# Attention output buffer doubled by batch parity, softmax denominators inverted in place, and the cross-product selection matrix moved to its own staging input

A Trainium2 kernel in raw Bass, reviewed for correctness before it was run.

## The reference

~~~python
import numpy as np
import jax
import jax.numpy as jnp
def _softmax(x, axis=-1):
    return jax.nn.softmax(x, axis=axis)
def _gelu(x):
    return jax.nn.gelu(x, approximate=True)
def _silu(x):
    return jax.nn.silu(x)
def _sigmoid(x):
    return jax.nn.sigmoid(x)
def _layernorm(x, axis=-1, eps=1e-05):
    m = jnp.mean(x, axis=axis, keepdims=True)
    v = jnp.var(x, axis=axis, keepdims=True)
    return (x - m) / jnp.sqrt(v + eps)
def _scatter_add(tgt, idx, src, axis=0):
    return tgt.at[idx].add(src)
def _segment_sum(src, seg, n):
    return jax.ops.segment_sum(src, seg, n)
kernel_name = 'mk_early_fusion_d1_tok_img1024_r4_ef8edb'
def setup_inputs(seed: int=0):
    np.random.seed(seed)
    _w = jnp.asarray
    def _rec_inputs():
        import jax
        import jax.numpy as jnp
        _rk = jax.random.key(seed)
        x = -0.00016672 + 0.999947 * jax.random.normal(jax.random.fold_in(_rk, 1), (8, 3, 96, 96), jnp.float32)
        txt = -0.000312475 + 0.578156 * jax.random.normal(jax.random.fold_in(_rk, 2), (8, 128, 256), jnp.float32)
        return (x, txt)
    x, txt = _rec_inputs()
    def _L0_tok_setup():
        import jax, jax.numpy as jnp
        import numpy as np
        IMAGE_SIZE = 96
        PATCH = 16
        N_EMBD = 256
        C = 3
        N_PATCHES = (IMAGE_SIZE // PATCH) ** 2
        PATCH_DIM = C * PATCH * PATCH
        key = jax.random.key(seed)
        kx, kw, kb, kp = jax.random.split(key, 4)
        B = 64
        x = jax.random.normal(kx, (B, C, IMAGE_SIZE, IMAGE_SIZE), dtype=jnp.float32)
        bound = 1.0 / np.sqrt(PATCH_DIM)
        W = jax.random.uniform(kw, (N_EMBD, PATCH_DIM), minval=-bound, maxval=bound, dtype=jnp.float32)
        b = jax.random.uniform(kb, (N_EMBD,), minval=-bound, maxval=bound, dtype=jnp.float32)
        pos_embd = jax.random.normal(kp, (1, N_PATCHES, N_EMBD), dtype=jnp.float32) * 0.02
        return {'x': x, 'W': W, 'b': b, 'pos_embd': pos_embd}
    _L0_tok_all = _L0_tok_setup()
    _L0_tok_in = {k: v for k, v in _L0_tok_all.items() if k in ('W', 'b', 'pos_embd')}
    del _L0_tok_all
    def _L0_attn_setup():
        import jax, jax.numpy as jnp
        import numpy as np
        B, T, D, H = (2, 512, 256, 16)
        HD = D // H
        key = jax.random.key(seed)
        ks = jax.random.split(key, 9)
        w = lambda k, shp: jax.random.normal(k, shp, jnp.float32) * 0.02
        return {'x': jax.random.normal(ks[0], (B, T, D), jnp.float32), 'Wq': w(ks[1], (D, D)), 'bq': jnp.zeros((D,), jnp.float32), 'Wk': w(ks[2], (D, D)), 'bk': jnp.zeros((D,), jnp.float32), 'Wv': w(ks[3], (D, D)), 'bv': jnp.zeros((D,), jnp.float32), 'Wo': w(ks[4], (D, D)), 'bo': jnp.zeros((D,), jnp.float32), 'Wqs': w(ks[5], (3, HD)), 'bqs': jnp.zeros((3,), jnp.float32), 'Wks': w(ks[6], (3, HD)), 'bks': jnp.zeros((3,), jnp.float32), 'Wvs': w(ks[7], (3, HD)), 'bvs': jnp.zeros((3,), jnp.float32), 'temp': jnp.float32(1.0)}
    _L0_attn_all = _L0_attn_setup()
    _L0_attn_in = {k: v for k, v in _L0_attn_all.items() if k in ('Wq', 'bq', 'Wk', 'bk', 'Wv', 'bv', 'Wo', 'bo', 'Wqs', 'bqs', 'Wks', 'bks', 'Wvs', 'bvs', 'temp')}
    del _L0_attn_all
    def _L0_ffn_setup():
        import jax, jax.numpy as jnp
        import numpy as np
        D_MODEL = 256
        D_HIDDEN = 1024
        NUM_EXPERTS = 8
        B, T = (2, 512)
        key = jax.random.key(seed)
        ks = jax.random.split(key, 8)
        s = 0.02
        x = jax.random.normal(ks[0], (B, T, D_MODEL), dtype=jnp.float32)
        Wg = jax.random.normal(ks[1], (D_MODEL, NUM_EXPERTS), dtype=jnp.float32) * s
        bg = jnp.zeros((NUM_EXPERTS,), dtype=jnp.float32)
        W1 = jax.random.normal(ks[2], (NUM_EXPERTS, D_MODEL, D_HIDDEN), dtype=jnp.float32) * s
        b1 = jnp.zeros((NUM_EXPERTS, D_HIDDEN), dtype=jnp.float32)
        W2 = jax.random.normal(ks[3], (NUM_EXPERTS, D_HIDDEN, D_MODEL), dtype=jnp.float32) * s
        b2 = jnp.zeros((NUM_EXPERTS, D_MODEL), dtype=jnp.float32)
        return {'x': x, 'Wg': Wg, 'bg': bg, 'W1': W1, 'b1': b1, 'W2': W2, 'b2': b2}
    _L0_ffn_all = _L0_ffn_setup()
    _L0_ffn_in = {k: v for k, v in _L0_ffn_all.items() if k in ('Wg', 'bg', 'W1', 'b1', 'W2', 'b2')}
    del _L0_ffn_all
    return {'x': x, 'txt': txt, 'L0_tok_W': _L0_tok_in['W'], 'L0_tok_b': _L0_tok_in['b'], 'L0_tok_pos_embd': _L0_tok_in['pos_embd'], 'L0_attn_Wq': _L0_attn_in['Wq'], 'L0_attn_bq': _L0_attn_in['bq'], 'L0_attn_Wk': _L0_attn_in['Wk'], 'L0_attn_bk': _L0_attn_in['bk'], 'L0_attn_Wv': _L0_attn_in['Wv'], 'L0_attn_bv': _L0_attn_in['bv'], 'L0_attn_Wo': _L0_attn_in['Wo'], 'L0_attn_bo': _L0_attn_in['bo'], 'L0_attn_Wqs': _L0_attn_in['Wqs'], 'L0_attn_bqs': _L0_attn_in['bqs'], 'L0_attn_Wks': _L0_attn_in['Wks'], 'L0_attn_bks': _L0_attn_in['bks'], 'L0_attn_Wvs': _L0_attn_in['Wvs'], 'L0_attn_bvs': _L0_attn_in['bvs'], 'L0_attn_temp': _L0_attn_in['temp'], 'L0_ffn_Wg': _L0_ffn_in['Wg'], 'L0_ffn_bg': _L0_ffn_in['bg'], 'L0_ffn_W1': _L0_ffn_in['W1'], 'L0_ffn_b1': _L0_ffn_in['b1'], 'L0_ffn_W2': _L0_ffn_in['W2'], 'L0_ffn_b2': _L0_ffn_in['b2']}
def reference(x, txt, L0_tok_W, L0_tok_b, L0_tok_pos_embd, L0_attn_Wq, L0_attn_bq, L0_attn_Wk, L0_attn_bk, L0_attn_Wv, L0_attn_bv, L0_attn_Wo, L0_attn_bo, L0_attn_Wqs, L0_attn_bqs, L0_attn_Wks, L0_attn_bks, L0_attn_Wvs, L0_attn_bvs, L0_attn_temp, L0_ffn_Wg, L0_ffn_bg, L0_ffn_W1, L0_ffn_b1, L0_ffn_W2, L0_ffn_b2):
    import jax
    import jax.numpy as jnp
    def _L0_tok_ref(x, W, b, pos_embd):
        import jax, jax.numpy as jnp
        import numpy as np
        IMAGE_SIZE = 96
        PATCH = 16
        N_EMBD = 256
        C = 3
        N_PATCHES = (IMAGE_SIZE // PATCH) ** 2
        PATCH_DIM = C * PATCH * PATCH
        B, Cc, H, Wd = x.shape
        p = PATCH
        Hp, Wp = (H // p, Wd // p)
        patches = x.reshape(B, Cc, Hp, p, Wp, p)
        patches = patches.transpose(0, 2, 4, 1, 3, 5)
        patches = patches.reshape(B, Hp * Wp, Cc * p * p)
        out = jnp.einsum('bnd,ed->bne', patches, W) + b + pos_embd
        return out
    def _L0_attn_ref(x, Wq, bq, Wk, bk, Wv, bv, Wo, bo, Wqs, bqs, Wks, bks, Wvs, bvs, temp):
        import jax, jax.numpy as jnp
        import numpy as np
        B, T, D, H = (2, 512, 256, 16)
        HD = D // H
        Bx, Tx, Dx = x.shape
        split = lambda y: y.reshape(Bx, Tx, H, HD).transpose(0, 2, 1, 3)
        q = split(x @ Wq.T + bq)
        k = split(x @ Wk.T + bk)
        v = split(x @ Wv.T + bv)
        q_stp = q @ Wqs.T + bqs
        k3 = k @ Wks.T + bks
        v3 = v @ Wvs.T + bvs
        cross_kv = jnp.cross(k3, v3, axis=-1)
        scores = (jnp.einsum('bhqd,bhkd->bhqk', q, k) + jnp.einsum('bhqc,bhkc->bhqk', q_stp, cross_kv)) * temp
        attn = jax.nn.softmax(scores, axis=-1)
        out = jnp.einsum('bhqk,bhkd->bhqd', attn, v)
        out = out.transpose(0, 2, 1, 3).reshape(Bx, Tx, Dx)
        return out @ Wo.T + bo
    def _L0_ffn_ref(x, Wg, bg, W1, b1, W2, b2):
        import jax, jax.numpy as jnp
        import numpy as np
        D_MODEL = 256
        D_HIDDEN = 1024
        NUM_EXPERTS = 8
        B, T = (2, 512)
        gate_logits = jnp.einsum('btd,de->bte', x, Wg) + bg
        gate_scores = jax.nn.softmax(gate_logits, axis=-1)
        top1_idx = jnp.argmax(gate_scores, axis=-1)
        top1_mask = jax.nn.one_hot(top1_idx, NUM_EXPERTS, dtype=x.dtype)
        top1_weight = jnp.sum(gate_scores * top1_mask, axis=-1, keepdims=True)
        h = jax.nn.silu(jnp.einsum('btd,edh->bteh', x, W1) + b1)
        o = jnp.einsum('bteh,ehd->bted', h, W2) + b2
        y = jnp.sum(o * top1_mask[..., None], axis=2) * top1_weight
        return y
    h = _L0_tok_ref(x, L0_tok_W, L0_tok_b, L0_tok_pos_embd)
    h = jnp.concatenate([h, txt], axis=1)
    h = h + _L0_attn_ref(_layernorm(h, axis=-1), L0_attn_Wq, L0_attn_bq, L0_attn_Wk, L0_attn_bk, L0_attn_Wv, L0_attn_bv, L0_attn_Wo, L0_attn_bo, L0_attn_Wqs, L0_attn_bqs, L0_attn_Wks, L0_attn_bks, L0_attn_Wvs, L0_attn_bvs, L0_attn_temp)
    h = h + _L0_ffn_ref(_layernorm(h, axis=-1), L0_ffn_Wg, L0_ffn_bg, L0_ffn_W1, L0_ffn_b1, L0_ffn_W2, L0_ffn_b2)
    return h
_drawn_inputs = setup_inputs
def setup_inputs(seed=0):
    import zlib
    import numpy as np
    out = dict(_drawn_inputs(seed))
    spreads = {'L0_attn_bq': (0.0, 0.8),
     'L0_attn_bk': (0.0, 0.8),
     'L0_attn_bv': (0.0, 0.1),
     'L0_attn_bo': (0.0, 0.1),
     'L0_attn_bqs': (0.0, 0.8),
     'L0_attn_bks': (0.0, 0.8),
     'L0_attn_bvs': (0.0, 0.8),
     'L0_ffn_bg': (0.0, 0.314),
     'L0_ffn_b1': (0.0, 0.685),
     'L0_ffn_b2': (0.0, 0.1)}
    factors = {'L0_tok_b': 3.19,
     'L0_tok_pos_embd': 3.462,
     'L0_attn_Wq': 4.165,
     'L0_attn_Wk': 4.922,
     'L0_attn_Wv': 2.87,
     'L0_attn_Wqs': 8.0,
     'L0_attn_Wks': 8.0,
     'L0_attn_Wvs': 8.0}
    for name, (base, spread) in spreads.items():
        noise = np.random.default_rng([zlib.crc32(name.encode()), seed]).standard_normal(out[name].shape)
        drawn = base * np.exp(spread * noise) if base else spread * noise
        out[name] = jnp.asarray(drawn.astype(out[name].dtype))
    for name, factor in factors.items():
        out[name] = (out[name] * factor).astype(out[name].dtype)
    return out
~~~

## The kernel before

This version passed the check below.

Parts that the change does not touch are left out, as marked.

~~~python
from contextlib import ExitStack
import numpy as np
import concourse.bass as bass
from concourse import mybir
F32 = mybir.dt.float32
F32R = mybir.dt.float32r
I32 = mybir.dt.int32
ACT = mybir.ActivationFunctionType
ALU = mybir.AluOpType
AX = mybir.AxisListType
B, NIMG, NTXT, D, H, HD = 8, 36, 128, 256, 16, 16
PATCH, CH, IMG = 16, 3, 96
PD = CH * PATCH * PATCH
T = NIMG + NTXT
C = T // 2
NBLK = 2 * B
NTOK = B * T
E, HID = 8, 1024
P = 128
SLOTS = 128
TILES = (NTOK - E) // SLOTS + E
G = 4
DC = D // P
KC = PD // P
HC = HID // P
EB = 3
EPS = 1e-5
CONST = {}
SMALL = {}
def _columns(table, *items):
    at = 0
    for name, width in items:
        table[name] = (at, at + width)
        at += width
    return at
CONST_W = _columns(CONST, ("ident", P), ("before", P), ("iota", P), ("sel", G * P), ("restart", P),
                   ("tile_start", 32), ("full", P), ("tokid", NBLK), ("backward", E))
SMALL_W = _columns(SMALL, ("bq", 2), ("bk", 2), ("bv", 2), ("bk_rows", G), ("bqs_rows", 1),
                   ("bks_rows", 1), ("bvs_rows", 1), ("temp", 1), ("b1", E * HC), ("wg", DC * E))
def host_constants():
    c = np.zeros((P, CONST_W), np.float32)
    def put(name, value):
        a, b = CONST[name]
        c[:value.shape[0], a:b] = value.reshape(value.shape[0], b - a)
    put("ident", np.eye(P, dtype=np.float32))
    put("before", np.triu(np.ones((P, P), np.float32), 1))
    put("iota", np.tile(np.arange(P, dtype=np.float32), (P, 1)))
    sel = np.zeros((P, G, P), np.float32)
    for h in range(H):
        for k in range(3):
            row = 32 * (h % 4) + HD + k
            sel[3 * h + k, h // 4, row] = 1.0
            sel[64 + 3 * h + k, h // 4, row] = -1.0
    put("sel", sel)
    restart = np.ones((P, E, NBLK), np.float32)
    restart[:, :, 0] = 0.0
    put("restart", restart)
    put("tile_start", np.tile(SLOTS * np.arange(32, dtype=np.float32), (P, 1)))
    put("full", np.ones((P, P), np.float32))
    tok = C * np.arange(NBLK, dtype=np.float32)[None, :] + np.arange(P, dtype=np.float32)[:, None] - NTOK
    put("tokid", tok)
    put("backward", np.tile(E - np.arange(E, dtype=np.float32), (P, 1)))
    return c
def program(nc, patches, tok_wt, tok_b, pos3, txt, const, small, wq, wk, wv, wk_pad, wv_t, wo_t, wo_pad, mq, ma, mb,
            bo, bg, w1, w2, b2, out):
    x2_dram = nc.dram_tensor("normed_rows", [NTOK + 1, D], F32).ap()
    h2_dram = nc.dram_tensor("residual_rows", [NTOK + 1, D], F32).ap()
    out_rows = out.rearrange("b t d -> (b t) d")
    with ExitStack() as ctx:
        def sb(name, shape, dt=F32, scope=ctx):
            return scope.enter_context(nc.sbuf_tensor(name, shape, dt))
        def sem(name):
            return ctx.enter_context(nc.semaphore(name))
        pair01 = ctx.enter_context(nc.psum_tensor("bank01", [P, 2, 512], F32))
        pair23 = ctx.enter_context(nc.psum_tensor("bank23", [P, 2, 512], F32))
        bank = [pair01[:, 0, :], pair01[:, 1, :], pair23[:, 0, :], pair23[:, 1, :]]
        bank += [ctx.enter_context(nc.psum_tensor(f"bank{i}", [P, 512], F32)) for i in range(4, 8)]
        Hs = sb("Hs", [C, NBLK, D])
        cst = sb("cst", [P, CONST_W])
        sml = sb("sml", [P, SMALL_W])
        stats = sb("stats", [C, NBLK, 6])
        mv = sb("mv", [C, NBLK, 2])
        sd = sb("sd", [C, NBLK])
        rstd = sb("rstd", [C, NBLK])
        with ExitStack() as st:
            pat_s = sb("pat_s", [P, KC, B * NIMG], F32, st)
            tokw_s = sb("tokw_s", [P, KC, D], F32, st)
            pos_s = sb("pos_s", [EB * NIMG, D], F32, st)
            tokb_s = sb("tokb_s", [EB * NIMG, D], F32, st)
            emb = sb("emb", [EB * NIMG, 3, D], F32, st)
            wq_s = sb("wq_s", [P, 2, D], F32, st)
            wk_s = sb("wk_s", [P, 2, D], F32, st)
            wv_s = sb("wv_s", [P, 2, D], F32, st)
            wkp_s = sb("wkp_s", [P, DC, 512], F32, st)
            wvt_s = sb("wvt_s", [P, DC, D], F32, st)
            wot_s = sb("wot_s", [P, 2, D], F32, st)
            bv_cols = sb("bv_cols", [P, 2, C], F32, st)
            mq_s = sb("mq_s", [P, D], F32, st)
            ma_s = sb("ma_s", [P, 2, P], F32, st)
            mb_s = sb("mb_s", [P, 2, P], F32, st)
            bo_s = sb("bo_s", [C, D], F32, st)
        W1s = sb("W1s", [P, E, DC, HID])
        with ExitStack() as at:
            wqh, wql = (sb(n, [P, DC, 512], F32R, at) for n in ("wqh", "wql"))
            wkh, wkl = (sb(n, [P, DC, 512], F32R, at) for n in ("wkh", "wkl"))
            wch, wcl = (sb(n, [P, DC, 2, P], F32R, at) for n in ("wch", "wcl"))
            wvh, wvl = (sb(n, [P, DC, D], F32R, at) for n in ("wvh", "wvl"))
            wo_s = sb("wo_s", [P, G, D], F32, at)
            sel_r = sb("sel_r", [P, G, P], F32R, at)
            qbias = sb("qbias", [P, G], F32, at)
            cbias = sb("cbias", [P, 2], F32, at)
            obias = sb("obias", [C, D], F32, at)
            xhat = sb("xhat", [P, 2, D], F32, at)
            xth, xtl = (sb(n, [P, DC, T], F32R, at) for n in ("xth", "xtl"))
            crossa = sb("crossa", [P, T], F32, at)
            prod = sb("prod", [P, T], F32, at)
            prodh, prodl = (sb(n, [P, T], F32R, at) for n in ("prodh", "prodl"))
            qh, ql = (sb(n, [P, 2, G, T], F32R, at) for n in ("qh", "ql"))
            kh, kl = (sb(n, [P, G, T], F32R, at) for n in ("kh", "kl"))
            kbh, kbl = (sb(n, [P, 2, G, 4, T], F32R, at) for n in ("kbh", "kbl"))
            V = sb("V", [P, 2, 2, H, 32], F32, at)
            mx = sb("mx", [C, 8, 2, 2], F32, at)
            pr = sb("pr", [P, 4, 2, 2, T], F32, at)
            prt = sb("prt", [P, 4, 2, T], F32, at)
            den = sb("den", [P, T], F32, at)
            rden = sb("rden", [P, T], F32, at)
            AO = sb("AO", [P, G, T], F32, at)
        W2s = sb("W2s", [P, E, HC, D])
        X2 = sb("X2", [C, NBLK, D])
        x2t = sb("x2t", [P, 2, 4, C])
        bg_s = sb("bg_s", [C, E])
        b2_s = sb("b2_s", [P, E, D])
        lg = sb("lg", [C, NBLK, E])
        lgmax = sb("lgmax", [C, NBLK])
        ex = sb("ex", [C, NBLK, E])
        exsum = sb("exsum", [C, NBLK])
# ... lines 137 to 165 left out
        Y = sb("Y", [P, D])
        def con(name, rows=P):
            a, b = CONST[name]
            return cst[0:rows, a:b]
# ... lines 170 to 173 left out
        ld_pat, ld_const, ld_txt, ld_small, ld_w, ld_img = (sem(n) for n in (
            "ld_pat", "ld_const", "ld_txt", "ld_small", "ld_w", "ld_img"))
        ld_w1, ld_w2, ld_b2, rows_out = (sem(n) for n in ("ld_w1", "ld_w2", "ld_b2", "rows_out"))
        pads_zero = sem("pads_zero")
        emb_ps, emb_done, posb_done = sem("emb_ps"), sem("emb_done"), sem("posb_done")
        fold_ps = sem("fold_ps")
        stats_done, aggr_done, sd_done, rstd_done = (sem(n) for n in ("stats_done", "aggr_done", "sd_done", "rstd_done"))
        parts_hi, parts_done = sem("parts_hi"), sem("parts_done")
        xhat_ok = sem("xhat_ok")
        xt_ps, xth_ok, xtl_ok = sem("xt_ps"), sem("xth_ok"), sem("xtl_ok")
# ... lines 184 to 189 left out
        t_ps, prt_ok, pv_ps = sem("t_ps"), sem("prt_ok"), sem("pv_ps")
        den_ok, rden_ok, ao_ok = sem("den_ok"), sem("rden_ok"), sem("ao_ok")
        o_ps, hb_ok, h_ok = sem("o_ps"), sem("hb_ok"), sem("h_ok")
        dve_step, aggr1, v_zero, bv_spread = sem("dve_step"), sem("aggr1"), sem("v_zero"), sem("bv_spread")
        hot_ok, rank_ps, slots_hot, slots_ps, lgsub_ok, ex_ok = (sem(n) for n in (
            "hot_ok", "rank_ps", "slots_hot", "slots_ps", "lgsub_ok", "ex_ok"))
        x2_ok, g_ps, g_ok, lg_ps = sem("x2_ok"), sem("g_ps"), sem("g_ok"), sem("lg_ps")
        ids_ok, et_ok = sem("ids_ok"), sem("et_ok")
        gx_in, gh_in, sc_out = sem("gx_in"), sem("gh_in"), sem("sc_out")
        tx_ps, tx_ok, l1_ps, z_ok, zt_ps, silu_ok, b1_ok, l2_ps, y1_ok, y_ok = (sem(n) for n in (
            "tx_ps", "tx_ok", "l1_ps", "z_ok", "zt_ps", "silu_ok", "b1_ok", "l2_ps", "y1_ok", "y_ok"))
        NW = 11
        PARTS = [(0, 80), (80, C)]
        def first(b):
            return isinstance(b, int) and b == 0
        def few(b):
            return isinstance(b, int) and b < 2
        def piece_bank(pb, piece_):
            alone = {"x": 0, "cross": 1, "q0": 2, "q1": 3, "k0": 4, "k1": 5, "v": 7}
            shared = {"x": 6, "cross": 7, "q0": 6, "k0": 7, "k1": 6, "q1": 6, "v": 7}
            return bank[(alone if first(pb) else shared)[piece_]]
        def kb_count(b, u):
            return 64 * (b - u) + 128
        block = ctx.enter_context(nc.Block())
        @block.sync
        def _(sp):
            sp.dma_start(pat_s[:, :, :], patches.rearrange("(k p) n -> p k n", p=P)).then_inc(ld_pat, 16)
            sp.dma_start(tokw_s[:, :, :], tok_wt.rearrange("(k p) e -> p k e", p=P)).then_inc(ld_pat, 16)
            sp.dma_start(pos_s[:, :], pos3).then_inc(ld_pat, 16)
            sp.dma_start(tokb_s[:, :], tok_b.partition_broadcast(EB * NIMG)).then_inc(ld_pat, 16)
            for a, b in ((NIMG, 68), (68, C)):
                sp.dma_start(Hs[a:b, 0:NBLK:2, :],
                             txt[:, a - NIMG:b - NIMG, :].rearrange("b p d -> p b d")).then_inc(ld_txt, 16)
            for a, b in PARTS:
                sp.dma_start(Hs[a:b, 1:NBLK:2, :],
                             txt[:, C - NIMG + a:C - NIMG + b, :].rearrange("b p d -> p b d")).then_inc(ld_txt, 16)
            sp.dma_start(cst[:, :], const).then_inc(ld_const, 16)
            sp.dma_start(sml[:, :], small).then_inc(ld_small, 16)
            for dst, src in ((wq_s, wq), (wk_s, wk), (wv_s, wv)):
                sp.dma_start(dst[:, :, :], src.rearrange("(k p) e -> p k e", p=P)).then_inc(ld_w, 16)
            for dst, src in ((wkp_s, wk_pad), (wvt_s, wv_t), (wot_s, wo_t)):
                sp.dma_start(dst[:, :, :], src.rearrange("(k p) e -> p k e", p=P)).then_inc(ld_w, 16)
            sp.dma_start(wo_s[:, :, :], wo_pad.rearrange("(k p) e -> p k e", p=P)).then_inc(ld_w, 16)
            sp.dma_start(mq_s[:, :], mq).then_inc(ld_w, 16)
            sp.dma_start(ma_s[:, :, :], ma).then_inc(ld_w, 16)
            sp.dma_start(mb_s[:, :, :], mb).then_inc(ld_w, 16)
            sp.dma_start(bo_s[:, :], bo.partition_broadcast(C)).then_inc(ld_w, 16)
            for b in range(B):
                m, k = b // EB, b % EB
                if k == 0:
                    sp.wait_ge(emb_done, m + 1)
                sp.dma_start(Hs[0:NIMG, 2 * b, :], emb[NIMG * k:NIMG * (k + 1), m, :]).then_inc(ld_img, 16)
            def k_blocks(pb, u):
                sp.wait_ge(kh_ok, 2 * pb + 2)
                for j in range(4):
                    sp.dma_start(kbh[32 * j:32 * j + 32, u, :, j, :].bitcast(F32),
                                 kh[32 * j:32 * j + 32, :, :].bitcast(F32)).then_inc(kb_ok[u], 16)
# ... lines 247 to 275 left out
        def _(pe):
            mm = nc.tensor.matmul
            pe.wait_ge(ld_pat, 64)
            for m in range(3):
# ... lines 280 to 283 left out
                last.then_inc(emb_ps, 1)
            pe.wait_ge(ld_w, 16 * NW)
            pe.wait_ge(ld_small, 16)
            for d in range(DC):
# ... lines 288 to 301 left out
            for i in range(2):
                last = mm(bank[7][0:C, 0:D], bv_cols[:, i, :], wot_s[:, i, :], start=(i == 0), stop=(i == 1))
            last.then_inc(fold_ps, 1)
            def passes(out_ap, w_hi, w_lo, x_hi, x_lo, more=False):
                terms = [(w, x, d) for w, x in ((w_hi, x_hi), (w_lo, x_hi), (w_hi, x_lo)) for d in range(DC)]
                for n, (w, x, d) in enumerate(terms):
                    last = mm(out_ap, w(d), x(d), start=(n == 0), stop=(not more and n == len(terms) - 1))
                return last
            def turn_x(pb):
                pe.wait_ge(xhat_ok, pb + 1)
                if not few(pb):
                    pe.wait_ge(ql_ok, 2 * pb)
                for c in range(2):
                    for d in range(DC):
                        last = nc.tensor.transpose(piece_bank(pb, "x")[:, P * (2 * d + c):P * (2 * d + c) + P],
                                                   xhat[:, c, P * d:P * d + P], ident)
                last.then_inc(xt_ps, 1)
            def cross_operands(pb):
                pe.wait_ge(xtl_ok, pb + 1)
                if not first(pb):
                    pe.wait_ge(v_ok, pb)
                for x in range(2):
                    last = passes(piece_bank(pb, "cross")[:, T * x:T * x + T], lambda d: wch[:, d, x, :], lambda d: wcl[:, d, x, :],
                                  lambda d: xth[:, d, :], lambda d: xtl[:, d, :])
                last.then_inc(cr_ps, 1)
            def out_projection(ob):
                pe.wait_ge(ao_ok, G * ob + G)
                if isinstance(ob, int) and ob == B - 1:
                    pe.wait_ge(h_ok, B - 1)
                elif isinstance(ob, int) and ob == B - 2:
                    pe.wait_ge(v_ok, B)
                else:
                    pe.wait_ge(kl_ok, 2 * ob + 5)
                for c in range(2):
                    for g in range(G):
                        last = mm(bank[7][0:C, D * c:D * c + D], AO[:, g, C * c:C * c + C], wo_s[:, g, :],
                                  start=(g == 0), stop=(g == G - 1))
                last.then_inc(o_ps, 1)
            def q_groups(pb, half):
                if half == 1 and not first(pb):
                    pe.wait_ge(kl_ok, 2 * pb + 2)
                for x in range(2):
                    g = 2 * half + x
                    last = passes(piece_bank(pb, f"q{half}")[:, T * x:T * x + T], lambda d: wqh[:, d, P * g:P * g + P],
                                  lambda d: wql[:, d, P * g:P * g + P], lambda d: xth[:, d, :], lambda d: xtl[:, d, :])
                last.then_inc(q_ps, 1)
            def k_groups(pb, half):
                if half == 1 and not first(pb):
                    pe.wait_ge(ql_ok, 2 * pb + 1)
                if half == 0:
                    pe.wait_ge(prods_ok, pb + 1)
                for x in range(2):
                    g = 2 * half + x
                    o = piece_bank(pb, f"k{half}")[:, T * x:T * x + T]
                    passes(o, lambda d: wkh[:, d, P * g:P * g + P], lambda d: wkl[:, d, P * g:P * g + P],
                           lambda d: xth[:, d, :], lambda d: xtl[:, d, :], more=True)
                    mm(o, sel_r[:, g, :], prodh[:, :], start=False, stop=False)
                    last = mm(o, sel_r[:, g, :], prodl[:, :], start=False, stop=True)
                last.then_inc(k_ps, 1)
            def v_rows(pb):
                if not few(pb):
                    pe.wait_ge(h_ok, pb - 1)
                for c in range(2):
                    last = passes(piece_bank(pb, "v")[0:C, D * c:D * c + D], lambda d: xth[:, d, C * c:C * c + C],
                                  lambda d: xtl[:, d, C * c:C * c + C], lambda d: wvh[:, d, :], lambda d: wvl[:, d, :])
                last.then_inc(v_ps, 1)
            def piece(k, pb):
                if k == 0:
                    turn_x(pb)
                elif k == 1:
                    cross_operands(pb)
                elif k == 2:
                    q_groups(pb, 0)
                elif k in (3, 4):
                    k_groups(pb, k - 3)
                elif k == 5:
                    if not few(pb):
                        out_projection(pb - 2)
                elif k == 6:
                    q_groups(pb, 1)
                else:
                    v_rows(pb)
            def scores(b, u, p):
                if p == 0:
                    pe.wait_ge(kb_ok[u], kb_count(b, u))
                if not (isinstance(b, int) and b == 0 and p == 0):
                    pe.wait_ge(sub_ok, 8 * b + p)
                g, j = p // 2, 2 * (p % 2)
                for c in range(2):
                    for n, (q, kb) in enumerate(((qh, kbh), (ql, kbh), (qh, kbl))):
                        last = mm(bank[c][0:C, 0:2 * T], q[:, u, g, C * c:C * c + C], kb[:, u, g, j:j + 2, :],
                                  start=(n == 0), stop=(n == 2))
                last.then_inc(s_ps, 1)
            def turn_probs(b, p):
                pe.wait_ge(exp_ok, 8 * b + p + 1)
                if not (isinstance(b, int) and b == 0 and p == 0):
                    pe.wait_ge(prt_ok, 8 * b + p)
                for x in range(2):
                    for k in range(2):
                        for c in range(2):
                            at_ = P * (2 * k + c)
                            last = nc.tensor.transpose(bank[2 + x][0:C, at_:at_ + P],
                                                       pr[:, p % 4, c, x, C * k:C * k + C], ident)
                last.then_inc(t_ps, 1)
            def weigh_values(b, u, p):
                g = p // 2
                if p == 0:
                    pe.wait_ge(v_ok, b + 1)
                if p % 2 == 0 and not (isinstance(b, int) and b == 0 and g < 2):
                    pe.wait_ge(ao_ok, G * b + g - 1)
                pe.wait_ge(prt_ok, 8 * b + p + 1)
                for h in (2 * p, 2 * p + 1):
                    j = h % 4
                    for k in range(2):
                        last = mm(bank[4 + g % 2][32 * j:32 * j + 32, 0:T], V[:, u, k, h, :], prt[:, h % 4, k, :],
                                  start=(k == 0), stop=(k == 1))
                last.then_inc(pv_ps, 1)
            def batch(b, u, project=True):
                for s in range(8):
                    scores(b, u, s)
                    tb, tu, tp = (b, u, s - 2) if s >= 2 else (b - 1, 1 - u, s + 6)
                    if s >= 2 or not first(b):
                        turn_probs(tb, tp)
                    if project:
                        piece(s, b + 1)
                    elif s == 5:
                        out_projection(b - 1)
                    if s >= 2 or not first(b):
                        weigh_values(tb, tu, tp)
            pe.wait_ge(parts_done, 1)
            pe.wait_ge(pads_zero, 1)
            for k in range(8):
                piece(k, 0)
            batch(0, 0)
            with pe.Fori(0, (B - 2) // 2) as i:
                batch(2 * i + 1, 1)
                batch(2 * i + 2, 0)
            batch(B - 1, 1, project=False)
            for p in (6, 7):
                turn_probs(B - 1, p)
                weigh_values(B - 1, 1, p)
            out_projection(B - 1)
            def turn_rows(q):
                pe.wait_ge(x2_ok, 2 * q + 2)
                if q >= 2:
                    pe.wait_ge(g_ok, q - 1)
                for x in range(2):
                    for d in range(DC):
                        n = 2 * x + d
                        last = nc.tensor.transpose(bank[q % 2][:, C * n:C * n + C], X2[:, 2 * q + x, P * d:P * d + P],
                                                   ident[0:C, 0:C])
                last.then_inc(g_ps, 1)
            def gate(q):
                pe.wait_ge(g_ok, q + 1)
                for x in range(2):
                    blk = 2 * q + x
                    for d in range(DC):
                        last = mm(bank[2][0:C, E * blk:E * blk + E], x2t[:, q % 2, 2 * x + d, :],
                                  smal("wg")[:, E * d:E * d + E], start=(d == 0), stop=(d == DC - 1))
                last.then_inc(lg_ps, 1)
# ... lines 462 to 466 left out
            pe.wait_ge(hot_ok, 1)
            mm(bank[3][0:C, 0:E * NBLK], con("before", C)[:, 0:C], onehot[:, :, :], start=True, stop=False)
            mm(bank[3][0:C, 0:E * NBLK], con("full", C)[:, 0:C], earlier[:, :, :], start=False, stop=True)
            mm(bank[4][:, 0:E], con("full", C), upto[:, :, NBLK - 1], start=True, stop=True).then_inc(rank_ps, 1)
            pe.wait_ge(slots_hot, 1)
            for blk in range(NBLK):
# ... lines 473 to 519 left out
        def _(act):
# ... lines 521 to 545 left out
            def values(pb, u):
                act.wait_ge(v_ps, pb + 1)
                fn(V[0:C, u, :, :, 0:HD], piece_bank(pb, "v")[0:C, :].rearrange("p (k h f) -> p k h f", k=2, h=H),
                   ACT.Copy).then_inc(v_ok, 1)
            def piece(k, pb, u):
                if k == 0:
                    high_x(pb)
# ... lines 553 to 621 left out
        def _(dve):
# ... lines 623 to 630 left out
            dve.wait_ge(ld_const, 16)
            dve.wait_ge(ld_small, 16)
            for i in range(2):
                last = v.tensor_scalar(bv_cols[:, i, :], con("full")[:, 0:C], smal("bv")[:, i:i + 1], None, ALU.mult)
            last.then_inc(bv_spread, 1)
            dve.wait_ge(ld_w, 16 * NW)
            temp = smal("temp")
            v.tensor_copy(wkh[:, :, :], wkp_s[:, :, :]).then_inc(parts_hi, 1)
            v.tensor_copy(wvh[:, :, :], wvt_s[:, :, :]).then_inc(parts_hi, 1)
            v.tensor_copy(sel_r[:, :, :], con("sel").rearrange("p (g n) -> p g n", g=G)).then_inc(parts_hi, 1)
            dve.wait_ge(fold_ps, 1)
            for d in range(DC):
                v.tensor_scalar(wqh[:, d, :], bank[3 + d][:, :], temp, None, ALU.mult).then_inc(parts_hi, 1)
            v.tensor_copy(wch[:, :, :, :], bank[5][:, :].rearrange("p (d x n) -> p d x n", d=DC, x=2)).then_inc(parts_hi, 1)
            v.tensor_scalar(qbias[:, :], bank[6][:, 0:G], smal("bqs_rows"), temp, ALU.add, ALU.mult)
            v.tensor_tensor(cbias[:, 0:1], bank[6][:, 4:5], smal("bks_rows"), ALU.add)
            v.tensor_tensor(cbias[:, 1:2], bank[6][:, 5:6], smal("bvs_rows"), ALU.add)
            v.tensor_tensor(obias[:, :], bank[7][0:C, 0:D], bo_s[:, :], ALU.add)
            dve.wait_ge(parts_hi, 6)
            v.tensor_tensor(wkl[:, :, :], wkp_s[:, :, :], wkh[:, :, :].bitcast(F32), ALU.subtract)
            v.tensor_tensor(wvl[:, :, :], wvt_s[:, :, :], wvh[:, :, :].bitcast(F32), ALU.subtract)
            for d in range(DC):
                v.scalar_tensor_tensor(wql[:, d, :], bank[3 + d][:, :], temp, wqh[:, d, :].bitcast(F32), ALU.mult, ALU.subtract)
            v.tensor_tensor(wcl[:, :, :, :], bank[5][:, :].rearrange("p (d x n) -> p d x n", d=DC, x=2),
                            wch[:, :, :, :].bitcast(F32), ALU.subtract).then_inc(parts_done, 1)
            def row_stats(round_):
# ... lines 657 to 665 left out
                dve.wait_ge(sd_done, round_)
                v.reciprocal(rstd[:, :], sd[:, :]).then_inc(rstd_done, 1)
                dve.wait_ge(rstd_done, round_)
            dve.wait_ge(ld_txt, 64)
# ... lines 670 to 685 left out
            def cross_products(pb):
                dve.wait_ge(cra_ok, pb + 1)
                v.scalar_tensor_tensor(prod[:, :], piece_bank(pb, "cross")[:, T:2 * T], cbias[:, 1:2], crossa[:, :],
                                       ALU.add, ALU.mult).then_inc(prod_ok, 1)
            def low_q(pb, u, half):
                dve.wait_ge(qh_ok, 2 * pb + half + 1)
# ... lines 692 to 696 left out
            def low_k(pb, u, half):
# ... lines 698 to 705 left out
                last.then_inc(kl_ok, 1)
            def add_out(ob):
                dve.wait_ge(hb_ok, ob + 1)
                dve.wait_ge(o_ps, ob + 1)
                rows = Hs[:, bass.ds(2 * ob, 2), :]
                v.tensor_tensor(rows, bank[7][0:C, :].rearrange("p (c d) -> p c d", c=2), rows, ALU.add).then_inc(h_ok, 1)
            def piece(k, pb, u):
                if k == 0:
                    low_x(pb)
                elif k == 1:
                    cross_products(pb)
                elif k == 5:
                    if not few(pb):
                        add_out(pb - 2)
                elif k in (2, 6):
# ... lines 721 to 726 left out
            def shift(b, p):
                if not (isinstance(b, int) and b == 0 and p < 4):
                    dve.wait_ge(t_ps, 8 * b + p - 3)
                dve.wait_ge(mx_ok, 8 * b + p + 1)
                v.tensor_tensor(pr[0:C, p % 4, :, :, :], scored, mx[:, p, :, :].unsqueeze(3).to_broadcast([C, 2, 2, T]),
                                ALU.subtract).then_inc(sub_ok, 1)
            scored = pair01[0:C, :, 0:2 * T].rearrange("p c (h t) -> p c h t", h=2)
            def take_sums(g):
                v.stream_shuffle(den[:, :], bank[4 + g % 2][:, 0:T], [16 + (i % 16) for i in range(32)]).then_inc(den_ok, 1)
            def normalise(b, g):
                dve.wait_ge(den_ok, G * b + g + 1)
                v.reciprocal(rden[:, :], den[:, :]).then_inc(rden_ok, 1)
                if g == 0 and not first(b):
                    dve.wait_ge(o_ps, b)
                dve.wait_ge(rden_ok, G * b + g + 1)
                v.tensor_tensor(AO[:, g, :], bank[4 + g % 2][:, 0:T], rden[:, :], ALU.mult).then_inc(ao_ok, 1)
            def batch(b, u, project=True, norm_next=True):
                for s in range(8):
                    find_max(b, s)
                    complete = s in (4, 6) or (s in (0, 2) and not first(b))
                    of, g = (b, s // 2 - 2) if s >= 4 else (b - 1, s // 2 + 2)
                    if complete:
                        take_sums(g)
                    shift(b, s)
                    if complete:
                        normalise(of, g)
                    if s == 6 and project and norm_next:
                        normed(b + 2)
                    if project:
                        piece(s, b + 1, 1 - u)
                    elif s == 5:
                        add_out(b - 1)
            dve.wait_ge(pads_zero, 1)
            normed(0)
            for k in range(8):
                piece(k, 0, 0)
                if k == 0:
                    normed(1)
            batch(0, 0)
            with dve.Fori(0, (B - 2) // 2 - 1) as i:
                batch(2 * i + 1, 1)
                batch(2 * i + 2, 0)
            batch(B - 3, 1)
            batch(B - 2, 0, norm_next=False)
            batch(B - 1, 1, project=False)
            for g in (2, 3):
                dve.wait_ge(pv_ps, 8 * (B - 1) + 2 * g + 2)
                take_sums(g)
                normalise(B - 1, g)
            add_out(B - 1)
            count = [0]
            def link(ins):
                count[0] += 1
                ins.then_inc(dve_step, 1)
                dve.wait_ge(dve_step, count[0])
            dve.wait_ge(h_ok, B)
            row_stats(2)
            for blk in range(NBLK):
                v.tensor_scalar(X2[:, blk, :], Hs[:, blk, :], mv[:, blk, 0:1], rstd[:, blk:blk + 1],
                                ALU.subtract, ALU.mult).then_inc(x2_ok, 1)
            dve.wait_ge(ld_b2, 32)
            dve.wait_ge(lg_ps, NBLK // 2)
# ... lines 789 to 793 left out
            link(v.tensor_tensor(hit[:, :, :], lg[:, :, :], wide, ALU.is_equal))
            link(v.tensor_tensor(hit[:, :, :], hit[:, :, :], con("backward", C).unsqueeze(1).to_broadcast([C, NBLK, E]), ALU.mult))
            link(v.tensor_reduce(firsthit[:, :], hit[:, :, :], AX.X, ALU.max))
            link(v.tensor_tensor(onehot[:, :, :].rearrange("p e b -> p b e"), hit[:, :, :],
                                 firsthit[:, :].unsqueeze(2).to_broadcast([C, NBLK, E]), ALU.is_equal))
            link(v.tensor_tensor_scan(upto[:, :, :].rearrange("p e b -> p (e b)"), con("restart", C),
                                      onehot[:, :, :].rearrange("p e b -> p (e b)"), 0.0, ALU.mult, ALU.add))
            v.tensor_tensor(earlier[:, :, :], upto[:, :, :], onehot[:, :, :], ALU.subtract).then_inc(hot_ok, 1)
            dve.wait_ge(ex_ok, 1)
# ... lines 803 to 826 left out
            v.tensor_tensor(tile_hot[:, :, 0, :], tile_hot[:, :, 0, :],
                            con("tokid", C).unsqueeze(2).to_broadcast([C, NBLK, TILES]), ALU.mult).then_inc(slots_hot, 1)
            link(v.tensor_tensor(et_cmp[:, :, :], tiles_upto[0:1, :].unsqueeze(1).to_broadcast([1, TILES, E]),
                                 con("iota", 1)[:, 0:TILES].unsqueeze(2).to_broadcast([1, TILES, E]), ALU.is_le))
# ... lines 831 to 847 left out
            def finish(t, e):
# ... lines 849 to 855 left out
                dve.wait_ge(y1_ok, t + 1)
                v.scalar_tensor_tensor(Y[:, :], y1[:, :], wslot[:, bass.ds(t, 1)], gh[:, :], ALU.mult, ALU.add).then_inc(y_ok, 1)
            dve.wait_ge(et_ok, 1)
            dve.wait_ge(ids_ok, 1)
# ... lines 860 to 867 left out
        def _(pool):
# ... lines 869 to 875 left out
            pool.wait_ge(v_zero, 1)
            g.memset(V[0:C, :, :, :, HD:32], 1.0).then_inc(pads_zero, 1)
            def parts_of_products(pb):
                pool.wait_ge(prod_ok, pb + 1)
                g.tensor_tensor(prodh[:, :], prod[:, :], con("full")[:, 0:1].to_broadcast([P, T]), ALU.mult).then_inc(prodh_ok, 1)
                pool.wait_ge(prodh_ok, pb + 1)
                g.tensor_tensor(prodl[:, :], prod[:, :], prodh[:, :].bitcast(F32), ALU.subtract).then_inc(prods_ok, 1)
# ... lines 883 to 917 left out
def kernel(x, txt, L0_tok_W, L0_tok_b, L0_tok_pos_embd, L0_attn_Wq, L0_attn_bq, L0_attn_Wk, L0_attn_bk, L0_attn_Wv,
# ... lines 919 to 937 left out
    for h in range(8):
        mq[h, :, h, :HD] = np.eye(HD, dtype=f)
        mq[h, :, h, HD:HD + 3] = wqs.T
    for h in range(H):
        for c in range(3):
            c1, c2 = (c + 1) % 3, (c + 2) % 3
            lo, hi = 3 * h + c, 64 + 3 * h + c
            ma[h // 8, h % 8, :, lo], ma[h // 8, h % 8, :, hi] = wks[c1], wks[c2]
            mb[h // 8, h % 8, :, lo], mb[h // 8, h % 8, :, hi] = wvs[c2], wvs[c1]
            bks_rows[lo], bks_rows[hi] = bks[c1], bks[c2]
            bvs_rows[lo], bvs_rows[hi] = bvs[c2], bvs[c1]
    bk_rows = np.zeros((G, 4, 32), f)
    bk_rows[:, :, :HD] = np.asarray(L0_attn_bk).reshape(G, 4, HD)
    small = np.zeros((P, SMALL_W), f)
    for name, value in (
        ("bq", np.asarray(L0_attn_bq).reshape(2, P).T), ("bk", np.asarray(L0_attn_bk).reshape(2, P).T),
        ("bv", np.asarray(L0_attn_bv).reshape(2, P).T), ("bk_rows", bk_rows.reshape(G, P).T),
        ("bqs_rows", bqs_rows.reshape(P, 1)), ("bks_rows", bks_rows.reshape(P, 1)), ("bvs_rows", bvs_rows.reshape(P, 1)),
        ("temp", np.broadcast_to(np.asarray(L0_attn_temp), (P, 1))),
        ("b1", np.asarray(L0_ffn_b1).reshape(E, HC, P).transpose(2, 0, 1).reshape(P, E * HC)),
        ("wg", np.asarray(L0_ffn_Wg).reshape(DC, P, E).transpose(1, 0, 2).reshape(P, DC * E)),
    ):
        a, b = SMALL[name]
        small[:, a:b] = value
    arrays = {
        "patches": patches, "tok_wt": np.asarray(L0_tok_W).T, "tok_b": np.asarray(L0_tok_b),
        "pos3": np.concatenate([np.asarray(L0_tok_pos_embd)[0]] * EB), "txt": np.asarray(txt),
        "const": host_constants(), "small": small, "wq": wq, "wk": wk, "wv": wv,
        "wk_pad": wk_pad.reshape(D, 512), "wv_t": wv.T, "wo_t": wo.T, "wo_pad": wo_pad.reshape(512, D),
        "mq": mq.reshape(P, D), "ma": ma.reshape(2, P, P).transpose(1, 0, 2), "mb": mb.reshape(2, P, P).transpose(1, 0, 2),
        "bo": np.asarray(L0_attn_bo), "bg": np.asarray(L0_ffn_bg), "w1": np.asarray(L0_ffn_W1),
        "w2": np.asarray(L0_ffn_W2), "b2": np.asarray(L0_ffn_b2),
    }
    arrays = {k: np.ascontiguousarray(a) for k, a in arrays.items()}
    nc = bacc.Bacc("TRN2", target_bir_lowering=False, num_devices=1)
    args = {k: nc.dram_tensor(f"in_{k}", a.shape, mybir.dt.from_np(a.dtype), kind="ExternalInput").ap()
            for k, a in arrays.items()}
    out = nc.dram_tensor("out_0", (B, T, D), F32, kind="ExternalOutput").ap()
    program(nc, out=out, **args)
    r = run_bass_kernel_spmd(nc, [{f"in_{k}": a for k, a in arrays.items()}], core_ids=[0])
    return r.results[0]["out_0"]
~~~

## The change

The normalised attention output `AO` gets two copies indexed by batch parity, so that normalising batch b need not wait for the output projection of batch b-1 to finish reading. SBUF is nearly full, so the space is paid for elsewhere. The separate `rden` tile goes away because `den` is inverted in place. The selection matrix leaves the permanent constant table and is loaded into a staging tile, `sel_s`, whose bytes `W1s` later reuses.

~~~diff
--- before.py
+++ after.py
@@ -32,9 +32,9 @@
     for name, width in items:
         table[name] = (at, at + width)
         at += width
     return at
-CONST_W = _columns(CONST, ("ident", P), ("before", P), ("iota", P), ("sel", G * P), ("restart", P),
+CONST_W = _columns(CONST, ("ident", P), ("before", P), ("iota", P), ("restart", P),
                    ("tile_start", 32), ("full", P), ("tokid", NBLK), ("backward", E))
 SMALL_W = _columns(SMALL, ("bq", 2), ("bk", 2), ("bv", 2), ("bk_rows", G), ("bqs_rows", 1),
                    ("bks_rows", 1), ("bvs_rows", 1), ("temp", 1), ("b1", E * HC), ("wg", DC * E))
 def host_constants():
@@ -44,15 +44,8 @@
         c[:value.shape[0], a:b] = value.reshape(value.shape[0], b - a)
     put("ident", np.eye(P, dtype=np.float32))
     put("before", np.triu(np.ones((P, P), np.float32), 1))
     put("iota", np.tile(np.arange(P, dtype=np.float32), (P, 1)))
-    sel = np.zeros((P, G, P), np.float32)
-    for h in range(H):
-        for k in range(3):
-            row = 32 * (h % 4) + HD + k
-            sel[3 * h + k, h // 4, row] = 1.0
-            sel[64 + 3 * h + k, h // 4, row] = -1.0
-    put("sel", sel)
     restart = np.ones((P, E, NBLK), np.float32)
     restart[:, :, 0] = 0.0
     put("restart", restart)
     put("tile_start", np.tile(SLOTS * np.arange(32, dtype=np.float32), (P, 1)))
@@ -60,9 +53,17 @@
     tok = C * np.arange(NBLK, dtype=np.float32)[None, :] + np.arange(P, dtype=np.float32)[:, None] - NTOK
     put("tokid", tok)
     put("backward", np.tile(E - np.arange(E, dtype=np.float32), (P, 1)))
     return c
-def program(nc, patches, tok_wt, tok_b, pos3, txt, const, small, wq, wk, wv, wk_pad, wv_t, wo_t, wo_pad, mq, ma, mb,
+def host_selection():
+    sel = np.zeros((P, G, P), np.float32)
+    for h in range(H):
+        for k in range(3):
+            row = 32 * (h % 4) + HD + k
+            sel[3 * h + k, h // 4, row] = 1.0
+            sel[64 + 3 * h + k, h // 4, row] = -1.0
+    return sel
+def program(nc, patches, tok_wt, tok_b, pos3, txt, const, small, sel, wq, wk, wv, wk_pad, wv_t, wo_t, wo_pad, mq, ma, mb,
             bo, bg, w1, w2, b2, out):
     x2_dram = nc.dram_tensor("normed_rows", [NTOK + 1, D], F32).ap()
     h2_dram = nc.dram_tensor("residual_rows", [NTOK + 1, D], F32).ap()
     out_rows = out.rearrange("b t d -> (b t) d")
@@ -98,8 +99,9 @@
             mq_s = sb("mq_s", [P, D], F32, st)
             ma_s = sb("ma_s", [P, 2, P], F32, st)
             mb_s = sb("mb_s", [P, 2, P], F32, st)
             bo_s = sb("bo_s", [C, D], F32, st)
+            sel_s = sb("sel_s", [P, G, P], F32, st)
         W1s = sb("W1s", [P, E, DC, HID])
         with ExitStack() as at:
             wqh, wql = (sb(n, [P, DC, 512], F32R, at) for n in ("wqh", "wql"))
             wkh, wkl = (sb(n, [P, DC, 512], F32R, at) for n in ("wkh", "wkl"))
@@ -122,10 +124,9 @@
             mx = sb("mx", [C, 8, 2, 2], F32, at)
             pr = sb("pr", [P, 4, 2, 2, T], F32, at)
             prt = sb("prt", [P, 4, 2, T], F32, at)
             den = sb("den", [P, T], F32, at)
-            rden = sb("rden", [P, T], F32, at)
-            AO = sb("AO", [P, G, T], F32, at)
+            AO = sb("AO", [P, 2, G, T], F32, at)
         W2s = sb("W2s", [P, E, HC, D])
         X2 = sb("X2", [C, NBLK, D])
         x2t = sb("x2t", [P, 2, 4, C])
         bg_s = sb("bg_s", [C, E])
@@ -197,9 +198,9 @@
         ids_ok, et_ok = sem("ids_ok"), sem("et_ok")
         gx_in, gh_in, sc_out = sem("gx_in"), sem("gh_in"), sem("sc_out")
         tx_ps, tx_ok, l1_ps, z_ok, zt_ps, silu_ok, b1_ok, l2_ps, y1_ok, y_ok = (sem(n) for n in (
             "tx_ps", "tx_ok", "l1_ps", "z_ok", "zt_ps", "silu_ok", "b1_ok", "l2_ps", "y1_ok", "y_ok"))
-        NW = 11
+        NW = 12
         PARTS = [(0, 80), (80, C)]
         def first(b):
             return isinstance(b, int) and b == 0
         def few(b):
@@ -233,8 +234,9 @@
             sp.dma_start(mq_s[:, :], mq).then_inc(ld_w, 16)
             sp.dma_start(ma_s[:, :, :], ma).then_inc(ld_w, 16)
             sp.dma_start(mb_s[:, :, :], mb).then_inc(ld_w, 16)
             sp.dma_start(bo_s[:, :], bo.partition_broadcast(C)).then_inc(ld_w, 16)
+            sp.dma_start(sel_s[:, :, :], sel).then_inc(ld_w, 16)
             for b in range(B):
                 m, k = b // EB, b % EB
                 if k == 0:
                     sp.wait_ge(emb_done, m + 1)
@@ -323,9 +325,9 @@
                 for x in range(2):
                     last = passes(piece_bank(pb, "cross")[:, T * x:T * x + T], lambda d: wch[:, d, x, :], lambda d: wcl[:, d, x, :],
                                   lambda d: xth[:, d, :], lambda d: xtl[:, d, :])
                 last.then_inc(cr_ps, 1)
-            def out_projection(ob):
+            def out_projection(ob, u):
                 pe.wait_ge(ao_ok, G * ob + G)
                 if isinstance(ob, int) and ob == B - 1:
                     pe.wait_ge(h_ok, B - 1)
                 elif isinstance(ob, int) and ob == B - 2:
@@ -333,9 +335,9 @@
                 else:
                     pe.wait_ge(kl_ok, 2 * ob + 5)
                 for c in range(2):
                     for g in range(G):
-                        last = mm(bank[7][0:C, D * c:D * c + D], AO[:, g, C * c:C * c + C], wo_s[:, g, :],
+                        last = mm(bank[7][0:C, D * c:D * c + D], AO[:, u, g, C * c:C * c + C], wo_s[:, g, :],
                                   start=(g == 0), stop=(g == G - 1))
                 last.then_inc(o_ps, 1)
             def q_groups(pb, half):
                 if half == 1 and not first(pb):
@@ -364,9 +366,9 @@
                 for c in range(2):
                     last = passes(piece_bank(pb, "v")[0:C, D * c:D * c + D], lambda d: xth[:, d, C * c:C * c + C],
                                   lambda d: xtl[:, d, C * c:C * c + C], lambda d: wvh[:, d, :], lambda d: wvl[:, d, :])
                 last.then_inc(v_ps, 1)
-            def piece(k, pb):
+            def piece(k, pb, u):
                 if k == 0:
                     turn_x(pb)
                 elif k == 1:
                     cross_operands(pb)
@@ -375,9 +377,9 @@
                 elif k in (3, 4):
                     k_groups(pb, k - 3)
                 elif k == 5:
                     if not few(pb):
-                        out_projection(pb - 2)
+                        out_projection(pb - 2, u)
                 elif k == 6:
                     q_groups(pb, 1)
                 else:
                     v_rows(pb)
@@ -422,26 +424,26 @@
                     tb, tu, tp = (b, u, s - 2) if s >= 2 else (b - 1, 1 - u, s + 6)
                     if s >= 2 or not first(b):
                         turn_probs(tb, tp)
                     if project:
-                        piece(s, b + 1)
+                        piece(s, b + 1, 1 - u)
                     elif s == 5:
-                        out_projection(b - 1)
+                        out_projection(b - 1, 1 - u)
                     if s >= 2 or not first(b):
                         weigh_values(tb, tu, tp)
             pe.wait_ge(parts_done, 1)
             pe.wait_ge(pads_zero, 1)
             for k in range(8):
-                piece(k, 0)
+                piece(k, 0, 0)
             batch(0, 0)
             with pe.Fori(0, (B - 2) // 2) as i:
                 batch(2 * i + 1, 1)
                 batch(2 * i + 2, 0)
             batch(B - 1, 1, project=False)
             for p in (6, 7):
                 turn_probs(B - 1, p)
                 weigh_values(B - 1, 1, p)
-            out_projection(B - 1)
+            out_projection(B - 1, 1)
             def turn_rows(q):
                 pe.wait_ge(x2_ok, 2 * q + 2)
                 if q >= 2:
                     pe.wait_ge(g_ok, q - 1)
@@ -636,9 +638,9 @@
             dve.wait_ge(ld_w, 16 * NW)
             temp = smal("temp")
             v.tensor_copy(wkh[:, :, :], wkp_s[:, :, :]).then_inc(parts_hi, 1)
             v.tensor_copy(wvh[:, :, :], wvt_s[:, :, :]).then_inc(parts_hi, 1)
-            v.tensor_copy(sel_r[:, :, :], con("sel").rearrange("p (g n) -> p g n", g=G)).then_inc(parts_hi, 1)
+            v.tensor_copy(sel_r[:, :, :], sel_s[:, :, :]).then_inc(parts_hi, 1)
             dve.wait_ge(fold_ps, 1)
             for d in range(DC):
                 v.tensor_scalar(wqh[:, d, :], bank[3 + d][:, :], temp, None, ALU.mult).then_inc(parts_hi, 1)
             v.tensor_copy(wch[:, :, :, :], bank[5][:, :].rearrange("p (d x n) -> p d x n", d=DC, x=2)).then_inc(parts_hi, 1)
@@ -732,25 +734,25 @@
                                 ALU.subtract).then_inc(sub_ok, 1)
             scored = pair01[0:C, :, 0:2 * T].rearrange("p c (h t) -> p c h t", h=2)
             def take_sums(g):
                 v.stream_shuffle(den[:, :], bank[4 + g % 2][:, 0:T], [16 + (i % 16) for i in range(32)]).then_inc(den_ok, 1)
-            def normalise(b, g):
+            def normalise(b, u, g):
                 dve.wait_ge(den_ok, G * b + g + 1)
-                v.reciprocal(rden[:, :], den[:, :]).then_inc(rden_ok, 1)
-                if g == 0 and not first(b):
-                    dve.wait_ge(o_ps, b)
+                v.reciprocal(den[:, :], den[:, :]).then_inc(rden_ok, 1)
+                if g == 0 and not few(b):
+                    dve.wait_ge(o_ps, b - 1)
                 dve.wait_ge(rden_ok, G * b + g + 1)
-                v.tensor_tensor(AO[:, g, :], bank[4 + g % 2][:, 0:T], rden[:, :], ALU.mult).then_inc(ao_ok, 1)
+                v.tensor_tensor(AO[:, u, g, :], bank[4 + g % 2][:, 0:T], den[:, :], ALU.mult).then_inc(ao_ok, 1)
             def batch(b, u, project=True, norm_next=True):
                 for s in range(8):
                     find_max(b, s)
                     complete = s in (4, 6) or (s in (0, 2) and not first(b))
-                    of, g = (b, s // 2 - 2) if s >= 4 else (b - 1, s // 2 + 2)
+                    of, of_u, g = (b, u, s // 2 - 2) if s >= 4 else (b - 1, 1 - u, s // 2 + 2)
                     if complete:
                         take_sums(g)
                     shift(b, s)
                     if complete:
-                        normalise(of, g)
+                        normalise(of, of_u, g)
                     if s == 6 and project and norm_next:
                         normed(b + 2)
                     if project:
                         piece(s, b + 1, 1 - u)
@@ -771,9 +773,9 @@
             batch(B - 1, 1, project=False)
             for g in (2, 3):
                 dve.wait_ge(pv_ps, 8 * (B - 1) + 2 * g + 2)
                 take_sums(g)
-                normalise(B - 1, g)
+                normalise(B - 1, 1, g)
             add_out(B - 1)
             count = [0]
             def link(ins):
                 count[0] += 1
@@ -961,9 +963,9 @@
         small[:, a:b] = value
     arrays = {
         "patches": patches, "tok_wt": np.asarray(L0_tok_W).T, "tok_b": np.asarray(L0_tok_b),
         "pos3": np.concatenate([np.asarray(L0_tok_pos_embd)[0]] * EB), "txt": np.asarray(txt),
-        "const": host_constants(), "small": small, "wq": wq, "wk": wk, "wv": wv,
+        "const": host_constants(), "sel": host_selection(), "small": small, "wq": wq, "wk": wk, "wv": wv,
         "wk_pad": wk_pad.reshape(D, 512), "wv_t": wv.T, "wo_t": wo.T, "wo_pad": wo_pad.reshape(512, D),
         "mq": mq.reshape(P, D), "ma": ma.reshape(2, P, P).transpose(1, 0, 2), "mb": mb.reshape(2, P, P).transpose(1, 0, 2),
         "bo": np.asarray(L0_attn_bo), "bg": np.asarray(L0_ffn_bg), "w1": np.asarray(L0_ffn_W1),
         "w2": np.asarray(L0_ffn_W2), "b2": np.asarray(L0_ffn_b2),
~~~

## The check

The check is the build for the chip, then a run in the instruction-level simulator with its race detector on. The run must end, and the outputs must be finite and agree with the reference within bounds. The ways it can end:

A. it passes
B. a data race: two accesses to the same memory (SBUF, PSUM or DRAM) that nothing orders, a PSUM bank conflict among them
C. a semaphore race: a wait that different increments can meet, or an increment or clear that is not ordered with a wait and can change what the wait sees
D. deadlock or hang: instructions wait on each other for ever, whether the build finds the cycle, the simulator stops, or the run times out
E. NaN or inf turns up in an output or on the way
F. wrong values: finite, but they differ from the reference by more than the check allows
G. a read of memory that was never written or still holds another tile's data, or an access out of bounds
H. the build refuses the kernel: no space, an operand or instruction that the hardware rules do not allow, or a check of the builder such as low-precision accumulation
I. the chip stops the program with an error

## The review, before the run

**AO parity.** Batches run as `batch(0, 0)`, `batch(2 * i + 1, 1)`, `batch(2 * i + 2, 0)`, `batch(B - 1, 1)`, so u is b mod 2.
- DVE writes slot u for groups 0 and 1 of b, and slot 1-u for groups 2 and 3 of b-1.
- PE in batch b calls `piece(s, b + 1, 1 - u)`, which reaches `out_projection(pb - 2, u)`. That is batch b-1 in slot 1-u.
- The unprojected batch 7 reads batch 6 from slot 0, and the final call reads batch 7 from slot 1. All of these agree.

**AO reuse.** Slot u was last read by projection b-2, and `dve.wait_ge(o_ps, b - 1)` is exactly its completion. In the first loop trip b is 1, so the wait is for 0, which always holds and is right for an unused slot. Groups 1 to 3 follow the group 0 wait in program order. `out_projection` still waits for `ao_ok` at `G * ob + G`.

**Ordering lost with the weaker wait.** DVE used to hold at s=4 until projection b-1 was done. Now the group 0 multiply, `low_k` half 1, and `find_max` and `shift` at s=5 can run earlier.
- The multiply reads bank 4. PE writes bank 4 again at s=6, after `ao_ok` reaches 4b+1.
- `low_k` half 1 reads bank 6. PE's `q_groups` half 1 waits for `kl_ok` at 2pb+2.
- Bank 7 is guarded by `kl_ok` at 2·ob+5, and `add_out` has its own `o_ps` wait.
- `take_sums` at s=4 stays behind scores 4, which PE issues after values 0 and 1.
- A weaker wait cannot add a deadlock.

**Selection matrix.** The `ld_w` loads are three weights, three padded or transposed weights, `wo_s`, `mq_s`, `ma_s`, `mb_s`, `bo_s` and `sel_s`. That is 12, matching `NW = 12`. Shapes are [128, 4, 128] on both sides, and the name is in the signature and in `arrays`. The copy to `sel_r` still increments `parts_hi`, so the count of 6 holds. DVE passes that wait before `parts_done`.

**Staging reuse.** Staging grows from about 37,264 to 39,312 bytes per partition, inside the 65,536 of `W1s` and still within expert 4's slice. The `W1s` load is not shown. It already had to wait for the `wkl` read of `wkp_s` and the `obias` read of `bo_s`, both later on DVE than the `sel_s` copy.

**Space.** The constant table drops 2,048 bytes, `rden` drops 656 and `AO` adds 2,624. The attention-phase peak falls by about 80 bytes from one that already fitted. Counted from the end of `W1s`, `AO` now ends about 2 KB further on, and the space after `W1s` is shared with the routing and expert tensors. Their writes should follow the last projection through `h_ok`, but some of those lines are hidden.

**In-place reciprocal, the least trusted place.** The read after write is closed: `den_ok` is awaited before the reciprocal and `rden_ok` before the multiply. What is new is that the multiply reads `den`, and the next `take_sums` overwrites it.
- Inside a batch, a later `find_max` and its `mx_ok` wait normally fall between the two.
- In the epilogue, group 2's multiply is followed only by `dve.wait_ge(pv_ps, 64)` and group 3's shuffle. The last value matmul (p=7) has no `ao_ok` wait, and p=6 needs only 30. So `pv_ps` does not prove that the group 2 multiply, `ao_ok` 31, has finished.
- What remains is one write after a read on one in-order engine. The Trainium skill's VectorE page documents same-engine stale data only for reads after writes, and a later instruction's write trails an earlier one's reads in the pipeline. A strict detector could still report it. The old code kept `den` and `rden` apart and never had this pair.

**Numerics and initialisation.** Reciprocal and product are unchanged. Every `AO` element read has been written over 128 partitions and T columns.

A 0.74, B 0.16, C 0.01, D 0.02, E 0.01, F 0.02, G 0.01, H 0.02, I 0.01

Forecast: A.

## The result

The version failed with a data race.

~~~text
RaceCondition: Single-core race (core 0)
WRITE(den) without proper synchronization with prior op READ(den) which is DVE instruction #379, but this WRITE is only synchronized with DVE instructions through #378.
Prior Instruction I-3132 : DVE TensorTensor wait:S[rden_ok]>=31 out=[dt.float32@AO_set+984:[[1312, 128], [1, 164]]] in=[dt.float32@bank4_set:[[512, 128], [1, 164]], dt.float32@den_set:[[164, 128], [1, 164]]] op=AluOpType.mult  update:S[ao_ok]++1
Current Instruction I-3134 : DVE StreamShuffle wait:S[pv_ps]>=64 out=[dt.float32@den_set:[[164, 128], [1, 164]]] in=[dt.float32@bank5_set:[[512, 128], [1, 164]]] mask=(16, 17, 18, 19, 20, 21, 22, 23, 24, 25, 26, 27, 28, 29, 30, 31, 16, 17, 18, 19, 20, 21, 22, 23, 24, 25, 26, 27, 28, 29, 30, 31)  update:S[den_ok]++1
~~~

## The repair

A later version passed the same check. Against the failing version:

~~~diff
--- before.py
+++ after.py
@@ -766,18 +766,19 @@
                     normed(1)
             batch(0, 0)
             with dve.Fori(0, (B - 2) // 2 - 1) as i:
                 batch(2 * i + 1, 1)
                 batch(2 * i + 2, 0)
             batch(B - 3, 1)
             batch(B - 2, 0, norm_next=False)
             batch(B - 1, 1, project=False)
             for g in (2, 3):
+                dve.wait_ge(ao_ok, G * (B - 1) + g)
                 dve.wait_ge(pv_ps, 8 * (B - 1) + 2 * g + 2)
                 take_sums(g)
                 normalise(B - 1, 1, g)
             add_out(B - 1)
             count = [0]
             def link(ins):
                 count[0] += 1
                 ins.then_inc(dve_step, 1)
                 dve.wait_ge(dve_step, count[0])
~~~

## Why

**The fault.** The change drops `rden` and inverts in place: `v.reciprocal(den[:, :], den[:, :])`. The multiply that fills `AO` now reads `den` itself. The last reader of `den` for a group is therefore the multiply, and the next writer is the following group's `v.stream_shuffle(den[:, :], ...)`. A write after a read on `den` now needs an order, and in the epilogue nothing supplies one.

**The two instructions.** The epilogue is `for g in (2, 3):` with b = B - 1 = 7.
- For group 2, `normalise(B - 1, 1, g)` waits for `rden_ok` at 4·7 + 2 + 1 = 31, then issues the multiply. That is I-3132: it waits on `rden_ok` >= 31, reads `den_set`, and writes `AO_set+984`. The offset fits u = 1, g = 2: 656 + 2·164 = 984.
- For group 3, DVE waits for `pv_ps` at 56 + 6 + 2 = 64 and then runs the shuffle. That is I-3134, which writes all of `den_set` from bank 5.

**Why neither wait covers the multiply.** Its completion is the 31st increment of `ao_ok`, and nothing waits for that before the shuffle. The `rden_ok` wait proves only that the reciprocal in front of the multiply has finished. This fits the message: ordered through #378, while the multiply is #379. The `pv_ps` wait goes through PE, but `weigh_values` for p = 6 waits only for `ao_ok` at 28 + 3 - 1 = 30, and p = 7 adds no `ao_ok` wait. PE cannot pass on a fact it never waited for.

**Why the version before passed.** There `den` was last read by the reciprocal. The multiply's own `rden_ok` wait proved that read finished before the next shuffle could issue. The multiply read `rden`, whose next writer was the following reciprocal. That reciprocal waited on `den_ok`, raised by a shuffle standing behind the multiply in DVE order. The separate tile was thus also what made the waits sufficient.

**Why the batches are not reported.** Successive `take_sums` calls are two steps apart. In between, `shift(b, s)` waits on `mx_ok` for the step that comes after the multiply. The body of `find_max` is among the lines left out. The repaired version passes with no new wait inside `batch`, which confirms that those places are ordered for this check.

**The repair.** One line, `dve.wait_ge(ao_ok, G * (B - 1) + g)`. At g = 3 it waits for 31, the group 2 multiply, before the shuffle may overwrite `den`. It is a real completion wait, so it orders the two accesses and does not merely silence the check. DVE waits for an instruction already ahead of it in its own queue, so the wait cannot hang. At g = 2 it waits for 30, the group 1 multiply. The failing run did not report that earlier shuffle, so the g = 2 wait appears redundant; a repair with the wait at g = 3 only is not run.

**Not involved.** The parity index on `AO`, the weaker `o_ps` wait (only for g == 0, so never in the epilogue), `sel_s`, `NW = 12` and the smaller constant table play no part. The repair leaves all of them as they were, and the version passes.

**Not settled.** Whether the simulator's values would have been wrong is not shown, since the run stopped at the race.

## On a chip

Nothing shown establishes harm on a chip. The skill's VectorE page reports measured stale data only for same-engine reads after writes, and its model of which Vector instructions are held back would not hold this shuffle (all operands start in quadrant 0). The two may therefore overlap, but no measurement shown says that the shuffle's writes overtake the multiply's reads.

## The review in hindsight

The review named the exact pair and counted it correctly: "`pv_ps` does not prove that the group 2 multiply, `ao_ok` 31, has finished". It even added that "A strict detector could still report it", then forecast A and gave B 0.16.

The step that went wrong is "What remains is one write after a read on one in-order engine", closed by "a later instruction's write trails an earlier one's reads in the pipeline". That argues about chip timing, and no page states it for a write after a read. The check asks something else: whether anything orders the two accesses.

The code already answered. Every reuse of `den` and `rden` in the version before was covered by a completion wait, on `rden_ok` or `den_ok`, although all the instructions are on DVE. The review noted that the old code "never had this pair". Having found the one pair without a wait, it should have put B first. Its other checks, on `AO` parity, `ld_w` counts and the banks, agree with the repaired version passing with those lines unchanged.

## What to carry to other kernels

When two tiles are merged or an operation is made in place, list the last reader and next writer of the surviving tile again: the old waits may have covered only the reader that used to be last. Do this in epilogues separately from the loop body, because the loop's other work may carry the ordering wait that the epilogue lacks. The race detector here reported a write after a read with both instructions on DVE, so program order alone does not close such a pair for this check.
